# A change to a kernel

A Trainium2 kernel in Tile. Each change is traced through the code before it is run; then its result is given, and at the end why.

## The inputs

The reference program's inputs, by name, type and shape:

~~~text
L0_attn_x: float32 [1, 2048, 512]
L0_attn_w_qkv: float32 [512, 1536]
L0_attn_w_out: float32 [512, 512]
L0_attn_q_gain: float32 [16]
L0_ffn_gate_w: float32 [512, 8]
L0_ffn_w_gate: float32 [8, 512, 352]
L0_ffn_w_up: float32 [8, 512, 352]
L0_ffn_w_down: float32 [8, 352, 512]
L0_ffn_sw_gate: float32 [512, 704]
L0_ffn_sw_up: float32 [512, 704]
L0_ffn_sw_down: float32 [704, 512]
~~~

## The kernel

This version passes the check below. Parts that the changes do not touch are left out, as marked.

~~~python
from contextlib import ExitStack
import numpy as np
import concourse.bass as bass
import concourse.tile as tile
from concourse import mybir
from concourse.masks import make_causal_mask, make_identity
from concourse._compat import with_exitstack
F32 = mybir.dt.float32
AF = mybir.ActivationFunctionType
ALU = mybir.AluOpType
AX = mybir.AxisListType
PSUM = bass.MemoryType.PSUM
P = 128
S = 2048
DM = 512
NH = 16
HD = 32
NC = DM // P
QB = 512
NB = S // QB
NT = S // P
TPB = QB // P
NE = 8
HE = 352
EPS_QK = 1e-6
EPS_LN = 1e-5
MASKED = -1e30
GAIN_MAX = 40.0
def rope_table():
    half = HD // 2
    inv_freq = np.float32(10000.0) ** (-np.arange(half, dtype=np.float32) / np.float32(half))
    theta = np.arange(S, dtype=np.float32)[:, None] * inv_freq[None, :]
# ... lines 33 to 39 stand in the diff
        tc.tile_pool(name="fconst", bufs=1) as fc,
        tc.tile_pool(name="f1", bufs=1) as f1,
        tc.tile_pool(name="f2", bufs=2) as f2,
        tc.tile_pool(name="f3", bufs=3) as f3,
        tc.tile_pool(name="fps_s", bufs=2, space=PSUM) as ps_s,
        tc.tile_pool(name="fps_av", bufs=1, space=PSUM) as ps_av,
        tc.tile_pool(name="fps_m", bufs=3, space=PSUM) as ps_m,
    ):
        ones = fc.tile([P, 32], F32, name="ones")
        nc.gpsimd.memset(ones, 1.0)
        KV, Q, PR = 7, 4, 3
        taken = [0]
        def carve(n, c):
            taken[0] += n
            return mem[:, taken[0] - n : taken[0]].rearrange("p (c m) -> p c m", c=c)
        k_at = [carve(QB, TPB) for _ in range(KV)]
        v_at = [carve(QB, TPB) for _ in range(KV)]
        q_at = [carve(QB, 1)[:, 0, :] for _ in range(Q)]
        qk_at = [carve(2 * QB, TPB) for _ in range(2)]
        pr_at = [carve(4 * QB, 4) for _ in range(PR)]
# ... lines 60 to 74 stand in the diff
        def later(k, what):
            due.setdefault(now[0] + k, []).append(what)
        def x_transposed(t):
            def step():
                pst = psum(f"fps_xT{t}")
                for c in range(NC):
                    nc.tensor.transpose(pst[:, c * P : (c + 1) * P], xs[t][:, c * P : (c + 1) * P], ident)
                nc.scalar.copy(xT[:, t, :], pst)
            return [step]
        def qkv(u, tl):
            g, b = divmod(u, NB)
            t = b * TPB + tl
            ps = []
            def part(cs):
                if not ps:
                    ps.append(psum(f"fps_qkv{u}_{tl}")[:, 0 : 3 * P].rearrange("p (s m) -> p s m", s=3))
                for c in cs:
                    nc.tensor.matmul(
                        ps[0],
# ... lines 94 to 100 left out
            def second():
                part((2, 3))
                nc.scalar.copy(qk_at[u % 2][:, tl, :].rearrange("p (s m) -> p s m", s=2), ps[0][:, 0:2, :])
                nc.scalar.copy(v_at[u % KV][:, tl, :], ps[0][:, 2, :])
                if tl == TPB - 1:
                    norm_rope(u)
            return [first, second]
        def norm_rope(u):
# ... lines 109 to 112 left out
            rn = small.tile([P, 2 * NH], F32, tag="rn", name=f"frn{u}")
            rn4 = rn.rearrange("p (t s h) -> p t s h", t=TPB, s=2)
            half = HD // 2
            rot = qk.rearrange("p t (a d) -> p t a d", d=2 * HD)
            t1, t2 = rot[:, :, :, 0:half], rot[:, :, :, half:HD]
            tiles = rope_sb[:, b * TPB : (b + 1) * TPB, :]
            cos = tiles[:, :, 0:half].unsqueeze(2).to_broadcast([P, TPB, 4, half])
            sin = tiles[:, :, half:HD].unsqueeze(2).to_broadcast([P, TPB, 4, half])
# ... lines 121 to 126 left out
            seed = []
            def roots():
                seed.append(inv_sqrt_seed(nc, small, rn, EPS_QK, f"frn{u}"))
            def scale():
                inv_sqrt_step(nc, small, rn, rn, EPS_QK, seed[0], f"frn{u}")
# ... lines 132 to 153 left out
            for what, k in zip(steps, (0, 0, 1, 1, 2, 2) if u < NB else (1, 2, 3, 4, 5, 6)):
                later(k, what)
            for s in range(2):
                shorts.append((now[0] + (3 if u < NB else 8), qk_transposed(u, s), u))
        ready = set()
        EARLY = 2
        def qk_transposed(u, s):
            def step():
                psr = psum(f"fps_qkT{u}_{s}")
                for tl in range(TPB):
                    nc.tensor.transpose(
                        psr[:, tl * P : (tl + 1) * P], qk_at[u % 2][:, tl, s * P : (s + 1) * P], ident
# ... lines 166 to 177 left out
        def project(t):
            ps = []
            def part(gs):
                if not ps:
                    ps.append(psum(f"fps_o{t}"))
                for g in gs:
                    nc.tensor.matmul(
                        ps[0], xs[t][:, g * P : (g + 1) * P], wo_sb[:, g, :], start=(g == 0), stop=(g == NC - 1)
                    )
            def first():
                part((0, 1))
            def second():
                part((2, 3))
                r = res.pop(t)
                nc.vector.tensor_tensor(r, ps[0], r, ALU.add)
                stats = small.tile([P, 6], F32, tag="ln_stats", name=f"fstats{t}")
                nc.vector.bn_stats(stats, r)
# ... lines 195 to 210 stand in the diff
                psx = psum(f"fps_x1T{t}")
                for c in range(NC):
                    nc.tensor.transpose(psx[:, c * P : (c + 1) * P], xs[t][:, c * P : (c + 1) * P], ident)
                x1T = x1T_at[t]
                nc.scalar.copy(x1T, psx)
                x1T_done(t, x1T)
                if t % TPB == TPB - 1:
                    shorts.insert(0, (now[0] + 1, gates(t // TPB), None))
            return step
        def gates(b):
            def back(by_e):
                def step():
                    pl = psum(f"fps_logits{b}")[:, 0:P]
# ... lines 224 to 228 left out
            def step():
                pg = psum(f"fps_gate{b}")[:, 0:P]
                for c in range(NC):
                    for i in range(TPB):
                        nc.tensor.matmul(
                            pg[32 * i : 32 * i + 32, :],
# ... lines 235 to 239 left out
                by_e = f2.tile([P, QB], F32, tag="y", name=f"fby_e{b}")[:, 0:P]
                nc.scalar.copy(by_e, pg)
                shorts.insert(0, (now[0] + 1, back(by_e), None))
            return step
        units = [(g, b, kt) for g in range(NC) for b in range(NB) for kt in range(TPB * (b + 1))]
        NU = len(units)
# ... lines 246 to 249 left out
        def offset(n):
            g, b, kt = units[n]
            return max(0, kt * P - b * QB)
        pss = {}
        def scores(n):
# ... lines 255 to 257 left out
            pss[n] = [ps_s.tile([P, 2, QB], F32, tag="s", name=f"fps_s{n}_{j}") for j in range(2)]
# ... lines 259 to 280 left out
        def sums(n):
# ... lines 282 to 286 left out
            if kt == 1:
                accs[g, b] = (
                    f2.tile([P, 3, QB], F32, tag="acc3", name=f"facc3_{g}_{b}"),
                    f2.tile([P, 1, QB], F32, tag="acc1", name=f"facc1_{g}_{b}"),
# ... lines 291 to 298 left out
        def values(n):
# ... lines 300 to 302 left out
            if kt == 0:
                avs[g, b] = ps_av.tile([P, QB], F32, tag="av", name=f"fps_av{g}_{b}")
# ... lines 305 to 309 left out
                    start=(kt == 0),
                    stop=(kt == TPB * b + TPB - 1),
                )
            if kt == TPB * b + TPB - 1:
                y = f2.tile([P, QB], F32, tag="y", name=f"fy{g}_{b}")
                nc.scalar.copy(y, avs.pop((g, b)))
                shorts.insert(0, (now[0] + 1, normalize(g, b, y), None))
        def normalize(g, b, y):
            def step():
                pm = psum(f"fps_sum{g}_{b}")
                for i in range(4):
                    acc = accs[g, b][i // 3]
# ... lines 322 to 336 stand in the diff
                        fetch(0)
                        fetch(1)
                    queue.extend((None, project(b * TPB + tl)) for tl in range(TPB))
            return step
        x1T_at = [x1T_kept[:, t * DM : (t + 1) * DM] for t in range(NT // 2)]
        passing = [a.rearrange("p t m -> p (t m)")[:, i : i + DM] for i in (0, DM) for a in qk_at]
        x1T_at += [passing[t % 4] for t in range(NT // 2, NT)]
        queue, shorts, read = [], [], []
        running = []
        def may_start(u, n):
            if u is None:
                return True
            old = u - KV
            return (u < 2 or (u - 2, 1) in ready) and (old < 0 or n - 2 > last_of[old // NB * NB + NB - 1])
        def long_step(n):
            if not running:
                if not queue or not may_start(queue[0][0], n):
                    return False
                running.extend(queue.pop(0)[1])
            running.pop(0)()
            if not running and not read and (not queue or queue[0][0] is None):
                read.append(n)
                x_is_read()
            return True
# ... lines 361 to 367 left out
        with tc.manual_schedule():
            tiles = [(u, tl) for u in range(NB) for tl in range(TPB)]
# ... lines 370 to 372 left out
                for step in qkv(*tiles[i]):
                    step()
            for i in range(2):
                x_transposed(i)[0]()
            for i in range(EARLY * TPB):
                now[0] = i - EARLY * TPB
                tile_step(i)
                for what in due.pop(now[0], []):
                    what()
                for _ in range(2):
                    short_step(now[0])
            scores_idle[0] = False
# ... lines 385 to 390 stand in the diff
                scores_idle[0] = n >= NU
                if n < NU:
                    g, b, kt = units[n]
                    if kt == 0:
                        assert {(g * NB + b, 0)} <= ready, (n, g, b)
                    if kt == b * TPB:
                        assert {(g * NB + b, 1)} <= ready, (n, g, b)
                    scores(n)
                    exps(n, 0)
                    exps(n, 1)
                    causal(n)
                if 0 <= n - 1 < NU:
                    sums(n - 1)
                if n < NT - EARLY * TPB:
# ... lines 405 to 418 stand in the diff
I32 = mybir.dt.int32
BF16 = mybir.dt.bfloat16
def load_expert(nc, dst, g_src, u_src, d_src):
    n = NC * HE
    full = HE // P
    nc.sync.dma_start(dst[:, 0:n].rearrange("p (c h) -> p c h", c=NC), g_src.rearrange("(c p) h -> p c h", p=P))
    nc.sync.dma_start(dst[:, n : 2 * n].rearrange("p (c h) -> p c h", c=NC), u_src.rearrange("(c p) h -> p c h", p=P))
    d = dst[:, 2 * n :].rearrange("p (c m) -> p c m", c=3)
    nc.sync.dma_start(d[:, 0:full, :], d_src[0 : full * P, :].rearrange("(c p) m -> p c m", p=P))
    nc.sync.dma_start(d[0 : HE - full * P, full, :], d_src[full * P : HE, :])
def inv_sqrt(nc, pool, dst, src, eps, name):
    n = src.shape[-1]
    y = pool.tile([P, n], F32, tag=f"is_y{n}", name=f"{name}_y")
    w = pool.tile([P, n], F32, tag=f"is_w{n}", name=f"{name}_w")
    nc.vector.tensor_scalar(src, src, eps, None, ALU.add)
    nc.vector.tensor_scalar(y.bitcast(I32), src.bitcast(I32), -0.5, float(0x5F3759DF), ALU.mult, ALU.add)
    for i in range(3):
        nc.vector.tensor_tensor(w, src, y, ALU.mult)
        nc.vector.scalar_tensor_tensor(w, w, -0.5, y, ALU.mult, ALU.mult)
        nc.vector.scalar_tensor_tensor(dst if i == 2 else y, w, 1.5, y, ALU.add, ALU.mult)
def inv_sqrt_seed(nc, pool, src, eps, name):
    n = src.shape[-1]
    y = pool.tile([P, n], F32, tag=f"is_y{n}", name=f"{name}_y")
    nc.scalar.activation(y, src, AF.Ln, bias=eps)
    nc.scalar.activation(y, y, AF.Exp, scale=-0.5)
    return y
def inv_sqrt_step(nc, pool, dst, src, eps, y, name):
    n = src.shape[-1]
    w = pool.tile([P, n], F32, tag=f"is_w{n}", name=f"{name}_w")
    nc.vector.scalar_tensor_tensor(w, src, eps, y, ALU.add, ALU.mult)
    nc.vector.scalar_tensor_tensor(w, w, -0.5, y, ALU.mult, ALU.mult)
    nc.vector.scalar_tensor_tensor(dst, w, 1.5, y, ALU.add, ALU.mult)
def shared_parts(shared):
    full = 2 * HE // P * P
    cut = lambda lo, n, c: shared[:, lo : lo + n].rearrange("p (c h) -> p c h", c=c)
    n = NC * full
    return cut(0, n, NC), cut(n, n, NC), cut(2 * n, NC * P, NC), cut(2 * n + NC * P, (full // P + 1) * DM, full // P + 1)
def load_shared_expert(nc, shared, sw_gate, sw_up, sw_down):
    wg, wu, wm, wd = shared_parts(shared)
    full = 2 * HE // P * P
    half = P // 2
    by_chunk = lambda a: a.rearrange("(c p) h -> p c h", p=P)
    nc.sync.dma_start(wg, by_chunk(sw_gate[:, 0:full]))
    nc.sync.dma_start(wu, by_chunk(sw_up[:, 0:full]))
    nc.sync.dma_start(wm[:, :, 0:half], by_chunk(sw_gate[:, full:]))
    nc.sync.dma_start(wm[:, :, half:], by_chunk(sw_up[:, full:]))
# ... lines 465 to 470 stand in the diff
        for t in range(NT):
            pst = ps_gl.tile([P, DM], F32, tag="x", name=f"ps_glT{t}")
            for c in range(NC):
                nc.tensor.transpose(pst[:, c * P : (c + 1) * P], xs[t][:, c * P : (c + 1) * P], ident)
            x1T = x1T_place(t)
            nc.scalar.copy(x1T, pst)
            x1T_done(t, x1T)
            pg = ps_gl.tile([P, NE], F32, tag="g", name=f"ps_gl{t}")
            for c in range(NC):
                nc.tensor.matmul(pg, x1T[:, c * P : (c + 1) * P], gw[:, c, 0:NE], start=(c == 0), stop=(c == NC - 1))
            nc.vector.tensor_copy(logits[:, t, :], pg)
def sparse_moe(tc, big, shared, xs, ident, logits, w_gate, w_up, w_down, x1d, x1Td, x1T_kept, yd, accd, out):
    nc = tc.nc
    NHC = (HE + P - 1) // P
    widths = [min(P, HE - c * P) for c in range(NHC)]
    with (
        tc.tile_pool(name="mconst", bufs=1) as mc,
        tc.tile_pool(name="m1", bufs=1) as m1,
        tc.tile_pool(name="m2", bufs=2) as m2,
        tc.tile_pool(name="m4", bufs=4) as m4,
        tc.tile_pool(name="m5", bufs=5) as m5,
        tc.tile_pool(name="ps_x", bufs=1, space=PSUM) as ps_x,
        tc.tile_pool(name="ps_gu", bufs=2, space=PSUM) as ps_gu,
        tc.tile_pool(name="ps_h", bufs=1, space=PSUM) as ps_h,
        tc.tile_pool(name="ps_d", bufs=2, space=PSUM) as ps_d,
    ):
        ones = mc.tile([P, P], F32, name="mones")
        nc.gpsimd.memset(ones, 1.0)
        lent_early = big[:, 5 * EW + NT // 2 * DM : 6 * EW]
        before = big[:, 3 * EW + 2 * NT * NTILES :][:, 0:P]
        nc.gpsimd.affine_select(before, ones, [[1, P]], ALU.is_gt, 0.0, base=0, channel_multiplier=-1)
# ... lines 502 to 508 left out
        after = 3 * EW + 2 * NT * NTILES
        places_i = big[:, after + P : after + 2 * P].bitcast(I32)
        nc.gpsimd.iota(places_i, [[1, P]], base=0, channel_multiplier=0)
        places = lent_early[:, 0:P]
        nc.vector.tensor_copy(places, places_i)
        row_i = m1.tile([P, 1], I32, name="row_i")
        nc.gpsimd.iota(row_i, [[0, 1]], base=0, channel_multiplier=1)
        row = mc.tile([P, 1], F32, name="row_number")
        nc.vector.tensor_copy(row, row_i)
        tile_no = places[:, 0:NT]
        at_place = big[:, 4 * EW : 4 * EW + NT * P].bitcast(BF16).rearrange("p (k t m) -> p k t m", k=2, t=NT)
        at_tile = big[:, 3 * EW : 3 * EW + 2 * NT * NTILES].bitcast(BF16)
        at_tile = at_tile.rearrange("p (k t d i) -> p k t d i", k=2, t=NT, d=2)
        rows_of = mc.tile([P, NTILES], I32, name="rows_of")
        taken = [(NE - 1) * EW]
# ... lines 524 to 534 stand in the diff
            stats = m2.tile([P, 6], F32, tag="ln_stats", name=f"stats{name}")
            nc.vector.bn_stats(stats, src)
            mv = m2.tile([P, 2], F32, tag="ln_mv", name=f"mv{name}")
            nc.vector.bn_aggr(mv, stats)
            rstd = m2.tile([P, 1], F32, tag="ln_rstd", name=f"rstd{name}")
            inv_sqrt(nc, m2, rstd, mv[:, 1:2], EPS_LN, f"ln{name}")
            nc.vector.tensor_scalar(dst, src, mv[:, 0:1], rstd, ALU.subtract, ALU.mult)
        def by_expert(name):
            return lent(NT * NE).rearrange("p (t e) -> p t e", t=NT)
        sc = by_expert("sc")
        def wide(a):
            return a.unsqueeze(2).to_broadcast([P, NT, NE])
        def reduced(src, op, name):
# ... lines 548 to 553 left out
        nc.vector.reciprocal(rsum, reduced(sc, ALU.add, "lsum"))
# ... lines 555 to 560 left out
        for k in range(2):
# ... lines 562 to 568 left out
            hots.append(hot)
            tops.append(top)
# ... lines 571 to 585 left out
        slot, start = (lent(2 * NT).rearrange("p (k t) -> p k t", k=2) for _ in range(2))
        def place():
# ... lines 588 to 629 left out
            nc.vector.tensor_scalar(table, expert, float(EW), None, ALU.mult)
        def place_choice(k):
            for t in range(0, NT, TPB):
                few = slice(t, t + TPB)
                nc.vector.tensor_tensor(
                    at_place[:, k, few, :],
                    slot[:, k, few].unsqueeze(2).to_broadcast([P, TPB, P]),
                    places.unsqueeze(1).to_broadcast([P, TPB, P]),
                    ALU.is_equal,
                )
            low, high = at_tile[:, k, :, 0, :], at_tile[:, k, :, 1, :]
            full = [P, NT, NTILES]
            nc.vector.tensor_tensor(
                low, start[:, k, :].unsqueeze(2).to_broadcast(full), tile_starts.unsqueeze(1).to_broadcast(full), ALU.is_equal
            )
            nc.gpsimd.tensor_tensor(high, low, tile_no.unsqueeze(2).to_broadcast(full), ALU.mult)
            nc.vector.tensor_scalar(low, low, row, None, ALU.mult)
        def locate():
            pl = ps_x.tile([P, 2 * NTILES], F32, tag="x", name="ps_rows_of")
            for k in range(2):
                for t in range(NT):
                    nc.tensor.matmul(
                        pl,
                        at_place[:, k, t, :],
                        at_tile[:, k, t, :, :].rearrange("p d i -> p (d i)"),
                        start=(k == 0 and t == 0),
                        stop=(k == 1 and t == NT - 1),
                    )
            tiles_of = lent(NTILES)
            nc.vector.tensor_scalar(tiles_of, pl[:, NTILES:], float(P), None, ALU.mult)
            nc.vector.tensor_tensor(rows_of, pl[:, 0:NTILES], tiles_of, ALU.add)
        def load_routed(e):
# ... lines 662 to 668 stand in the diff
                a = x1T_kept[:, b * BT * DM : (b + 1) * BT * DM]
            else:
                n = b - NBL // 2
                a = spare[:, 0 : BT * DM] if n == 0 else big[:, (n - 1) * BT * DM : n * BT * DM]
            return a
        def read_block(b):
# ... lines 675 to 713 stand in the diff
            for tl, pd in enumerate(pds):
                for j in range(CH - 1):
                    nc.tensor.matmul(
                        pd, hid[:, j, tl * P : (tl + 1) * P], wd[:, j, :], start=(j == 0), stop=False
                    )
            for tl, pd in enumerate(pds):
                rows = slice(tl * P // 2, (tl + 1) * P // 2)
                nc.tensor.matmul(
                    pd, hid[rows, CH - 1, tl * P : (tl + 1) * P], wd[rows, CH - 1, :], start=False, stop=True
                )
            for tl, pd in enumerate(pds):
                done(b * BT + tl, pd)
        DIRECT = 2 * BT
        def row_of(t):
            if t < DIRECT:
                held[t] = xs[t]
            else:
                held[t] = m5.tile([P, DM], F32, tag="row", name=f"x1_{t}")
                nc.sync.dma_start(held[t], x1d[t * P : (t + 1) * P, :])
        def first_done(t, pd):
            x1 = held.pop(t)
# ... lines 735 to 744 left out
        def transposed(i):
            src = fetched.pop(i)
# ... lines 747 to 749 left out
            xT = m2.tile([P, NC, P], F32, tag="xT", name=f"xT{i}")
            nc.any.tensor_copy(xT, pst)
            return xT
        def hidden_transposed(i, h):
# ... lines 754 to 756 left out
            hT = m2.tile([P, NHC, P], F32, tag="hT", name=f"hT{i}")
# ... lines 758 to 760 left out
        def down(i, hT, at_e):
            pd = ps_d.tile([P, DM], F32, tag="d", name=f"ps_dr{i}")
            for c, w in enumerate(widths):
                nc.tensor.matmul(
                    pd,
                    hT[:w, c, :],
                    big[:w, bass.ds(at_e + (2 * NC * HE + c * DM), DM)],
# ... lines 768 to 773 left out
        def with_experts(t, acc):
            for k in range(2):
                y = m4.tile([P, DM], F32, tag="y", name=f"y{k}_{t}")
# ... lines 777 to 783 left out
        def read_rows(b):
            for t in range(b * BT, (b + 1) * BT):
                row_of(t)
            for t in range(b * BT - HALF, (b + 1) * BT - HALF):
                held[t] = m5.tile([P, DM], F32, tag="row", name=f"old{t}")
                nc.sync.dma_start(held[t], accd[t * P : (t + 1) * P, :])
        def early_rows(t):
            with_experts(t, held[t])
        def old_rows(t):
            acc = held.pop(t)
            with_experts(t, acc)
            finish(t, acc)
        def second_done(t, pd):
            acc = held.pop(t)
            nc.vector.tensor_tensor(acc, pd, acc, ALU.add)
# ... lines 799 to 821 stand in the diff
            xT = transposed(0)
            shared_down(NBL // 2 - 1, first_done)
            read_block(NBL // 2)
            def routed(todo, first_xT):
                prev, xT = None, first_xT
                for i in todo:
                    if i + 3 in todo:
                        fetch(i + 3)
                    at_e = nc.tensor.value_load(table[0:1, i : i + 1], min_val=0, max_val=(NE - 1) * EW)
                    for kind, at in (("g", 0), ("u", NC * HE)):
                        ps = ps_gu.tile([P, HE], F32, tag=kind, name=f"ps_{kind}r{i}")
                        for c in range(NC):
                            nc.tensor.matmul(
                                ps,
                                xT[:, c, :],
                                big[:, bass.ds(at_e + (at + c * HE), HE)],
# ... lines 838 to 840 left out
                        if kind == "g":
                            h = m2.tile([P, HE], F32, tag="h", name=f"h{i}")
                            nc.scalar.activation(h, ps, AF.Silu)
# ... lines 844 to 847 left out
                        else:
                            nc.vector.tensor_tensor(h, ps, h, ALU.mult)
# ... lines 850 to 855 left out
            shared_up(NBL // 2, 0)
# ... lines 857 to 859 left out
        with tc.If(needed > 0), in_order():
            for i in range(USUAL, NTILES):
                fetch(i)
            last = routed(range(USUAL, NTILES), transposed(USUAL))
            hT = hidden_transposed(last[0], last[1])
            down(last[0], hT, last[2])
        with in_order():
            work = {}
            for b in range(NBL // 2, NBL):
                first = b * BT
                work[b] = [lambda t=first + k: early_rows(t) for k in range(BT)]
                work[b] += [lambda t=first - HALF + k: old_rows(t) for k in range(BT)]
            for b in range(NBL // 2, NBL):
                for j in range(CH):
                    if (b, j) != (NBL // 2, 0):
                        shared_up(b, j)
                    if j == 0:
                        if b > NBL // 2:
                            shared_down(b - 1, second_done)
                        read_rows(b)
                        if b + 1 < NBL:
                            read_block(b + 1)
                    elif work[b]:
                        work[b].pop(0)()
            shared_down(NBL - 1, second_done)
def general_attention(tc, mem, more, x1d, xs, wq_sb, wo_sb, gain, rope_sb, ident, pow_mh, layer_norm, small):
    nc = tc.nc
    with (
        tc.tile_pool(name="aconst2", bufs=1) as ac,
        tc.tile_pool(name="pp", bufs=6) as pp,
        tc.tile_pool(name="ps_s", bufs=5, space=PSUM) as ps_s,
        tc.tile_pool(name="ps_av", bufs=1, space=PSUM) as ps_av,
        tc.tile_pool(name="ps_m", bufs=2, space=PSUM) as ps_m,
    ):
        mask = ac.tile([P, P], F32, name="mask")
        make_causal_mask(nc, mask, MASKED)
        kT, vn = ([
            mem[:, (i * NB + b) * NC * QB : (i * NB + b + 1) * NC * QB].rearrange("p (c m) -> p c m", c=NC)
            for b in range(NB)
        ] for i in range(2))
        def turn(at, n, t, w):
            return more[:, at + t % n * w : at + (t % n + 1) * w]
        sq_at = mem[:, 2 * NB * NC * QB : 2 * NB * NC * QB + 2 * DM]
        qks, qTs = {}, {}
        def qkv(t):
            b, tl = divmod(t, TPB)
            pst = ps_m.tile([P, QB], F32, tag="m", name=f"ps_xT{t}")
            for c in range(NC):
                nc.tensor.transpose(pst[:, c * P : (c + 1) * P], xs[t][:, c * P : (c + 1) * P], ident)
            xT = turn(0, 2, t, DM).rearrange("p (c m) -> p c m", c=NC)
            nc.vector.tensor_copy(xT.rearrange("p c m -> p (c m)"), pst)
            qk = turn(2 * DM, 2, t, 2 * DM)
            for s in range(3):
                psq = ps_m.tile([P, QB], F32, tag="m", name=f"ps_qkv{t}_{s}")
# ... lines 914 to 921 left out
                dst = qk[:, s * DM : (s + 1) * DM] if s < 2 else vn[b][:, tl, :]
# ... lines 923 to 925 left out
            rn = small.tile([P, 2 * NH], F32, tag="rn", name=f"rn{t}")
# ... lines 927 to 934 left out
            half = HD // 2
            even = qk.rearrange("p (h r d) -> p h r d", r=2, d=HD)[:, :, 0, :]
            t1, t2 = even[:, :, 0:half], even[:, :, half:HD]
            cos = rope_sb[:, t, 0:half].unsqueeze(1).to_broadcast([P, NH, half])
            sin = rope_sb[:, t, half:HD].unsqueeze(1).to_broadcast([P, NH, half])
# ... lines 940 to 947 left out
        def qk_transposed(t):
            b, tl = divmod(t, TPB)
            qk = qks.pop(t)
            qTs[t] = turn(6 * DM, 3, t, DM).rearrange("p (c m) -> p c m", c=NC)
            for s, dst in ((0, qTs[t]), (1, kT[b][:, :, tl * P : (tl + 1) * P])):
                psr = ps_m.tile([P, NC, P], F32, tag="m", name=f"ps_qkT{t}_{s}")
# ... lines 954 to 958 left out
        def probabilities(t, g, i):
            b, tl = divmod(t, TPB)
            r = slice(32 * i, 32 * i + 32)
            if i == 0:
                sums[t, g] = small.tile([P, 4, NB], F32, tag="sums", name=f"sums{t}_{g}")
            mx = small.tile([P, NB], F32, tag="mx", name=f"mx{t}_{g}_{i}")
            st = []
            for j in range(b + 1):
                w = QB if j < b else (tl + 1) * P
                ps = ps_s.tile([P, QB], F32, tag="s", name=f"ps_s{t}_{g}_{i}_{j}")
                nc.tensor.matmul(
                    ps[:, :w], qTs[t][r, g, :], kT[j][r, g, :w], start=True, stop=(j < b)
                )
                if j == b:
                    nc.tensor.matmul(ps[:, w - P : w], ident, mask, start=False, stop=True)
                nc.vector.tensor_reduce(
                    mx[:, j : j + 1], ps[:, :w], AX.X, ALU.max, negate=(b == 0)
                )
                st.append((ps, w))
            negmax = mx[:, 0:1]
            if b > 0:
                nm = small.tile([P, 1], F32, tag="nm", name=f"nm{t}_{g}_{i}")
# ... lines 981 to 983 left out
            for j, (ps, w) in enumerate(st):
                e = pp.tile([P, QB], F32, tag="p", name=f"p{t}_{g}_{i}_{j}")
                nc.scalar.activation(
                    e[:, :w], ps[:, :w], AF.Exp, bias=negmax, accum_out=sums[t, g][:, i, j : j + 1]
                )
                pr.append((e, w))
            return t, g, i, pr
        def values(t, g, i, pr):
            b, tl = divmod(t, TPB)
            h = 4 * g + i
            if i == 0:
                avs[t, g] = ps_av.tile([P, P], F32, tag="av", name=f"ps_av{t}_{g}")
            av = avs[t, g]
            for j, (e, w) in enumerate(pr):
                pm = ps_m.tile([P, QB], F32, tag="m", name=f"ps_pT{t}_{g}_{i}_{j}")
                for at in range(0, w, P):
                    nc.tensor.transpose(pm[:, at : at + P], e[:, at : at + P], ident)
                pT = pp.tile([P, QB], F32, tag="pT", name=f"pT{t}_{g}_{i}_{j}")
                nc.any.tensor_copy(pT[:, :w], pm[:, :w])
# ... lines 1003 to 1012 left out
            if g == 0:
                yT[t] = turn(9 * DM, 2, t, DM).rearrange("p (c m) -> p c m", c=NC)
            sm = sums.pop((t, g))
            rec = small.tile([P, 4], F32, tag="rec", name=f"rec{t}_{g}")
            if b > 0:
                nc.vector.tensor_reduce(rec, sm[:, :, : b + 1], AX.X, ALU.add)
                nc.vector.reciprocal(rec, rec)
            else:
                nc.vector.reciprocal(rec, sm[:, :, 0])
            wide = small.tile([P, 4, HD], F32, tag="wide", name=f"wide{t}_{g}")
            nc.gpsimd.tensor_copy(wide, rec.unsqueeze(2).to_broadcast([P, 4, HD]))
            pm = ps_m.tile([P, QB], F32, tag="m", name=f"ps_rec{t}_{g}")
            nc.tensor.transpose(pm[:, 0:P], wide.rearrange("p h d -> p (h d)"), ident)
            recT = small.tile([P, P], F32, tag="recT", name=f"recT{t}_{g}")
            nc.any.tensor_copy(recT, pm[:, 0:P])
            nc.vector.tensor_tensor(yT[t][:, g, :], avs.pop((t, g)), recT, ALU.mult)
        def project(t):
            y = yT.pop(t)
            po = ps_m.tile([P, QB], F32, tag="m", name=f"ps_o{t}")
# ... lines 1032 to 1040 left out
        last = None
        for t in range(NT):
            if t + ahead < NT:
                qkv(t + ahead)
            for g in range(NC):
                for i in range(4):
                    now = probabilities(t, g, i)
                    if last is not None:
                        values(*last)
                    last = now
# ... lines 1051 to 1054 left out
        values(*last)
# ... lines 1056 to 1073 left out
):
    nc = tc.nc
    const = ctx.enter_context(tc.tile_pool(name="const", bufs=1))
    small = ctx.enter_context(tc.tile_pool(name="small", bufs=4))
# ... lines 1078 to 1082 left out
    big = const.tile([P, NE * EW], F32, name="big")
    shared = const.tile([P, 2 * EW], F32, name="shared")
    logits = const.tile([P, NT, NE], F32, name="logits")
    taken = [NE * EW]
    def carve(n):
        taken[0] -= n
        return big[:, taken[0] : taken[0] + n]
    xa = carve(NT * DM).rearrange("p (t m) -> p t m", t=NT)
    xs = [xa[:, t, :] for t in range(NT)]
    dram = ctx.enter_context(tc.tile_pool(name="dram", bufs=1, space=bass.MemoryType.DRAM))
    x1d = dram.tile([S, DM], F32, name="x1d")
    x1Td = dram.tile([P, NT // 2 * DM], F32, name="x1Td")
    yd = dram.tile([NTILES * P, DM], F32, name="yd")
    accd = dram.tile([S // 2, DM], F32, name="accd")
    x1T_kept = big[:, 5 * EW : 5 * EW + NT // 2 * DM]
    def x1T_done(t, a):
        n = t - NT // 2
        if n >= 0:
            nc.sync.dma_start(x1Td[:, n * DM : (n + 1) * DM], a)
    def layer_norm(dst, src):
        stats = small.tile([P, 6], F32, tag="ln_stats", name="ln_stats")
        nc.vector.bn_stats(stats, src)
        mv = small.tile([P, 2], F32, tag="ln_mv", name="ln_mv")
        nc.vector.bn_aggr(mv, stats)
        rstd = small.tile([P, 1], F32, tag="ln_rstd", name="ln_rstd")
# ... lines 1108 to 1113 stand in the diff
        gain = ac.tile([P, NH], F32, name="gain")
        nc.sync.dma_start(gain, q_gain.partition_broadcast(P))
        wq_sb = [carve(3 * DM) for _ in range(NC)]
        def load_x(b):
            for t in range(b * TPB, (b + 1) * TPB):
                nc.sync.dma_start(xs[t], x[0, t * P : (t + 1) * P, :])
        def load_w(g):
            cols = slice(g * P, (g + 1) * P)
            for c in range(NC):
                nc.sync.dma_start(
                    wq_sb[c].rearrange("p (s m) -> p s m", s=3)[:, :, cols],
                    w_qkv[c * P : (c + 1) * P, :].rearrange("p (s m) -> p s m", s=3)[:, :, cols],
                )
# ... lines 1127 to 1142 left out
        mem = big[:, 0 : taken[0]]
        gabs = ac.tile([P, NH], F32, name="gabs")
        nc.vector.scalar_tensor_tensor(gabs, gain, -1.0, gain, ALU.mult, ALU.max)
        neg_gmax = ac.tile([P, 1], F32, name="neg_gmax")
        nc.vector.tensor_reduce(neg_gmax, gabs, AX.X, ALU.max, negate=True)
        small_gain = ac.tile([P, 1], F32, name="small_gain")
        nc.vector.tensor_scalar(small_gain, neg_gmax, -GAIN_MAX, None, ALU.is_ge)
        choice = ac.tile([P, 1], mybir.dt.int32, name="choice")
        nc.vector.tensor_copy(choice, small_gain)
        bounded = nc.values_load(
            choice[0:1, 0:1], min_val=0, max_val=1, skip_runtime_bounds_check_because="it is a comparison"
        )
        with tc.If(bounded > 0) as branch:
# ... lines 1156 to 1162 stand in the diff
            load_shared()
            def x1T_place(t):
# ... lines 1165 to 1170 stand in the diff
    "L0_attn_w_qkv",
    "L0_attn_w_out",
    "L0_attn_q_gain",
    "L0_ffn_gate_w",
    "L0_ffn_w_gate",
    "L0_ffn_w_up",
    "L0_ffn_w_down",
    "L0_ffn_sw_gate",
    "L0_ffn_sw_up",
    "L0_ffn_sw_down",
]
_OUTS = [((1, S, DM), "float32")]
def kernel(**inputs):
# ... lines 1184 to 1192 left out
    for name, a in given.items():
        arrays[f"in_{name}_dram"] = a
        args.append(
            nc.dram_tensor(f"in_{name}_dram", a.shape, _mybir.dt.from_np(a.dtype), kind="ExternalInput").ap()
        )
    for i, (shape, dtype) in enumerate(_OUTS):
        dt = _mybir.dt.from_np(_np.dtype(dtype))
        args.append(nc.dram_tensor(f"out_{i}_dram", shape, dt, kind="ExternalOutput").ap())
# ... lines 1201 to 1205 left out
~~~

## The check

Each version is built for the chip and then run in the instruction-level simulator with its race detector on. The run must end, and the outputs must be finite and agree with the reference within bounds. A version can fail by a data race, a semaphore race, a deadlock, NaN or inf, wrong values, a read of memory that it has not written, or a refusal by the build. The simulator fills memory that was never written with NaN and refuses most reads of bytes that still belong to an earlier tile. Tile gives a tile its slot at its first write; tiles of one tag take their slots in the order in which the code first writes them, while other ready work may be reordered; a deadlock over slots is found when the kernel is built. The race detector takes semaphore waits and drains, with what follows from them, as order. Queue order serves between TensorE's matmuls and transposes, except in the row-tile case below; on another engine it does not order a compute instruction's write after an earlier compute instruction's read, whatever the distance. It also counts as data races, when nothing orders them, two engines on one PSUM bank and 32-partition quadrant, reads included; two matmuls from different row tiles of one tiling mode into one bank and quadrant; and two Pool instructions in which different Q7 cores both read or both write the same 16 partitions, the cores being counted from each operand's start partition. A wait on an engine's compute instruction covers its earlier compute instructions. Most reads of SBUF or PSUM bytes last written under another tensor's name are refused, padding included.

## Change 1, to the kernel above

~~~diff
--- before.py
+++ after.py
@@ -33,7 +33,7 @@
     return np.concatenate([np.cos(theta), np.sin(theta)], axis=1).astype(np.float32)
 def fast_attention(
     tc, mem, xT, xa, x, x1d, wq_sb, wo_sb, gain, rope_sb, gw, logits, ident, neg_gmax, small, x_is_read,
-    x1T_kept, x1T_done,
+    x1T_kept, x1T_done, more_pieces,
 ):
     nc = tc.nc
     with (
@@ -60,15 +60,12 @@
         sq_at = carve(2 * QB, 4)
         xs = [xa[:, t, :] for t in range(NT)]
         scores_idle = [True]
-        lone = [0, None]
+        turn = [0]
         def psum(name):
             if scores_idle[0]:
-                lone[0] += 1
-                if lone[0] % 7 in (3, 5):
-                    lone[1] = ps_s.tile([P, 2, QB], F32, tag="s", name=name)
-                    return lone[1][:, 0, :]
-                if lone[0] % 7 in (4, 6):
-                    return lone[1][:, 1, :]
+                turn[0] += 1
+                if turn[0] % 5 in (2, 4):
+                    return ps_s.tile([P, 2, QB], F32, tag="s", name=name)[:, 0, :]
             return ps_m.tile([P, QB], F32, tag="m", name=name)
         due = {}
         now = [0]
@@ -195,16 +192,23 @@
                 mv = small.tile([P, 2], F32, tag="ln_mv", name=f"fmv{t}")
                 nc.vector.bn_aggr(mv, stats)
                 seed = []
+                last = now[0] + 1 >= NU
                 def normed():
                     rstd = small.tile([P, 1], F32, tag="ln_rstd", name=f"frstd{t}")
-                    inv_sqrt_step(nc, small, rstd, mv[:, 1:2], EPS_LN, seed[0], f"fln{t}")
+                    if last:
+                        inv_sqrt(nc, small, rstd, mv[:, 1:2], EPS_LN, f"fln{t}")
+                    else:
+                        inv_sqrt_step(nc, small, rstd, mv[:, 1:2], EPS_LN, seed[0], f"fln{t}")
                     nc.vector.tensor_scalar(xs[t], r, mv[:, 0:1], rstd, ALU.subtract, ALU.mult)
                     nc.sync.dma_start(x1d[t * P : (t + 1) * P, :], xs[t])
                     shorts.append((now[0] + 1, gate_transposed(t), None))
                     if t + 2 < NT:
                         fetch(t + 2)
-                later(1, lambda: seed.append(inv_sqrt_seed(nc, small, mv[:, 1:2], EPS_LN, f"fln{t}")))
-                later(2, normed)
+                if last:
+                    normed()
+                else:
+                    later(1, lambda: seed.append(inv_sqrt_seed(nc, small, mv[:, 1:2], EPS_LN, f"fln{t}")))
+                    later(2, normed)
             return [first, second]
         def gate_transposed(t):
             def step():
@@ -322,15 +326,21 @@
                     nc.tensor.matmul(pm[32 * i : 32 * i + 32, :], ones, acc[:, i % 3, :], start=True, stop=True)
                 del accs[g, b]
                 rec = f1.tile([P, QB], F32, tag="rec", name=f"frec{g}_{b}")
+                if now[0] >= NU:
+                    nc.vector.reciprocal(rec, pm)
+                    later(1, lambda: divide(rec, 1.0))
+                    return
                 nc.scalar.activation(rec, pm, AF.Ln)
                 nc.scalar.activation(rec, rec, AF.Exp, scale=-1.0)
-                later(1, lambda: divide(rec, pm))
-            def divide(rec, pm):
+                later(1, lambda: refine(rec, pm))
+            def refine(rec, pm):
                 nc.vector.tensor_tensor(pm, pm, rec, ALU.mult)
                 nc.vector.scalar_tensor_tensor(rec, pm, -2.0, rec, ALU.add, ALU.mult)
+                divide(rec, -1.0)
+            def divide(rec, sign):
                 by_tile = lambda a: a.rearrange("p (t m) -> p t m", t=TPB)
                 nc.vector.scalar_tensor_tensor(
-                    xa[:, b * TPB : (b + 1) * TPB, g * P : (g + 1) * P], by_tile(y), -1.0, by_tile(rec), ALU.mult, ALU.mult
+                    xa[:, b * TPB : (b + 1) * TPB, g * P : (g + 1) * P], by_tile(y), sign, by_tile(rec), ALU.mult, ALU.mult
                 )
                 if g == NC - 1:
                     if b == 0:
@@ -385,6 +395,7 @@
             for u in range(NB, NC * NB):
                 for tl in range(TPB):
                     queue.append((u, qkv(u, tl)))
+            fillers = more_pieces(psum, [mem[:, i * QB : i * QB + W] for i in (2, 3)])
             n = 0
             while n < NU + 2 or queue or running or shorts or due:
                 now[0] = n
@@ -405,14 +416,21 @@
                     tile_step(n + EARLY * TPB)
                 else:
                     long_step(n)
+                    if n >= NU:
+                        long_step(n)
                 if 0 <= n - 2 < NU:
                     values(n - 2)
                 for what in due.pop(n, []):
                     what()
+                if n - NU in (0, 7, 8, 9):
+                    fillers.pop(0)()
                 short_step(n)
                 if n >= NU:
                     short_step(n)
+                if n - NU in (2, 3):
+                    fillers.pop(0)()
                 n += 1
+            assert not fillers
 EW = 2 * NC * HE + 3 * DM
 NTILES = (2 * S + NE * (P - 1)) // P
 USUAL = 2 * S // P + NE // 2
@@ -465,6 +483,37 @@
     nc.sync.dma_start(wd[:, 0 : full // P, :], by_chunk(sw_down[0:full, :]))
     for rows in (slice(0, half), slice(half, P)):
         nc.sync.dma_start(wd[rows, full // P, :], sw_down[full:, :])
+CH = (2 * HE + P - 1) // P
+BT = 2
+W = BT * P
+def hidden(a):
+    return a.rearrange("p (c m) -> p c m", c=CH)
+def shared_up_piece(nc, shared, x, hid, j, psum, act):
+    wg, wu, wm, _ = shared_parts(shared)
+    x = x.rearrange("p (t c m) -> p t c m", t=BT, c=NC)
+    def product(tag, w, lo):
+        ps = psum(tag)
+        for c in range(NC):
+            nc.tensor.matmul(
+                ps.rearrange("p (t m) -> p t m", t=BT),
+                w[:, c, lo : lo + P],
+                x[:, :, c, :],
+                start=(c == 0),
+                stop=(c == NC - 1),
+            )
+        return ps
+    if j < CH - 1:
+        pg = product("g", wg, j * P)
+        nc.scalar.activation(act, pg, AF.Silu)
+        pu = product("u", wu, j * P)
+        nc.vector.tensor_tensor(hid[:, j, :], pu, act, ALU.mult)
+    else:
+        half = P // 2
+        pm = product("u", wm, 0)
+        nc.scalar.activation(act[half:, :], pm[:half, :], AF.Silu)
+        nc.vector.tensor_tensor(hid[0:half, j, 0:P], pm[half:, 0:P], act[half:, 0:P], ALU.mult)
+        nc.vector.tensor_tensor(hid[half:, j, P:], pm[half:, P:], act[half:, P:], ALU.mult)
+HID0 = 2 * EW - CH * W
 def gate_logits(tc, xs, gw, logits, ident, x1T_place, x1T_done):
     nc = tc.nc
     with tc.tile_pool(name="ps_gl", bufs=2, space=PSUM) as ps_gl:
@@ -524,11 +573,6 @@
         def lent(n):
             taken[0] += n
             return big[:, taken[0] - n : taken[0]]
-        CH = 6
-        BT = 2
-        W = BT * P
-        def hidden(a):
-            return a.rearrange("p (c m) -> p c m", c=CH)
         hid_lent = [hidden(lent(CH * W)) for _ in range(2)]
         spare = m1.tile([P, CH * W], F32, name="spare")
         def layer_norm(dst, src, name):
@@ -662,7 +706,7 @@
             load_expert(nc, big[:, e * EW : (e + 1) * EW], w_gate[e], w_up[e], w_down[e])
         HALF = NT // 2
         NBL = NT // BT
-        wg, wu, wm, wd = shared_parts(shared)
+        wd = shared_parts(shared)[3]
         hids, held = {}, {}
         def block_of_x(b):
             if b < NBL // 2:
@@ -675,39 +719,19 @@
             n = b - NBL // 2
             nc.sync.dma_start(block_of_x(b), x1Td[:, n * BT * DM : (n + 1) * BT * DM])
         def hid_of(b):
+            if b == 0:
+                return hidden(big[:, HID0 : HID0 + CH * W])
             if b == NBL // 2 - 1:
                 return hidden(spare[:, :])
             if b < NBL // 2:
                 return hid_lent[b % 2]
             return hidden(big[:, (3 * BT * DM + b % 2 * CH * W) :][:, 0 : CH * W])
         def shared_up(b, j):
-            x = block_of_x(b).rearrange("p (t c m) -> p t c m", t=BT, c=NC)
-            hid = hid_of(b)
             name = f"s{b}_{j}"
-            def product(tag, w, lo):
-                ps = ps_gu.tile([P, W], F32, tag=tag, name=f"ps_{tag}{name}")
-                for c in range(NC):
-                    nc.tensor.matmul(
-                        ps.rearrange("p (t m) -> p t m", t=BT),
-                        w[:, c, lo : lo + P],
-                        x[:, :, c, :],
-                        start=(c == 0),
-                        stop=(c == NC - 1),
-                    )
-                return ps
-            if j < CH - 1:
-                pg = product("g", wg, j * P)
-                act = m2.tile([P, HE], F32, tag="h", name=f"act{name}")[:, 0:W]
-                nc.scalar.activation(act, pg, AF.Silu)
-                pu = product("u", wu, j * P)
-                nc.vector.tensor_tensor(hid[:, j, :], pu, act, ALU.mult)
-            else:
-                half = P // 2
-                pm = product("u", wm, 0)
-                act = m2.tile([P, HE], F32, tag="h", name=f"act{name}")[:, 0:W]
-                nc.scalar.activation(act[half:, :], pm[:half, :], AF.Silu)
-                nc.vector.tensor_tensor(hid[0:half, j, 0:P], pm[half:, 0:P], act[half:, 0:P], ALU.mult)
-                nc.vector.tensor_tensor(hid[half:, j, P:], pm[half:, P:], act[half:, P:], ALU.mult)
+            def psum(tag):
+                return ps_gu.tile([P, W], F32, tag=tag, name=f"ps_{tag}{name}")
+            act = m2.tile([P, HE], F32, tag="h", name=f"act{name}")[:, 0:W]
+            shared_up_piece(nc, shared, block_of_x(b), hid_of(b), j, psum, act)
         def shared_down(b, done):
             hid = hid_of(b)
             pds = [ps_d.tile([P, DM], F32, tag="d", name=f"ps_ds{b * BT + tl}") for tl in range(BT)]
@@ -799,23 +823,24 @@
             finish(t, acc)
         in_order = lambda: tc.manual_schedule(engines={mybir.EngineType.PE, mybir.EngineType.SP})
         with in_order():
-            loads = {(0, 0): 0, (0, 3): 1, (1, 0): 2, (1, 4): 3, (2, 0): 4, (2, 3): 6, (3, 1): 7, (3, 5): 5}
-            for b in range(NBL // 2):
+            loads = {(1, 0): 0, (1, 1): 1, (1, 3): 2, (2, 4): 3, (2, 5): 4, (3, 0): 6, (3, 2): 7, (3, 5): 5}
+            for tl in range(BT):
+                row_of(tl)
+            for b in range(1, NBL // 2):
                 for j in range(CH):
                     shared_up(b, j)
                     if j == 0:
-                        if b > 0:
-                            shared_down(b - 1, first_done)
+                        shared_down(b - 1, first_done)
                         for tl in range(BT):
                             row_of(b * BT + tl)
                     if (b, j) in loads:
                         load_routed(loads[b, j])
-                    if (b, j) == (0, 3):
+                    if (b, j) == (1, 3):
                         count()
                         place()
-                    if (b, j) in ((0, 4), (1, 0)):
-                        place_choice(b)
-                    if (b, j) == (1, 3):
+                    if (b, j) in ((1, 4), (2, 0)):
+                        place_choice(b - 1)
+                    if (b, j) == (2, 3):
                         locate()
             for i in range(3):
                 fetch(i)
@@ -1108,6 +1133,13 @@
         nc.gpsimd.tensor_scalar(rstd, mv[:, 1:2], EPS_LN, None, ALU.add)
         nc.gpsimd.tensor_tensor(rstd, rstd, pow_mh[:, 0:1], ALU.pow)
         nc.vector.tensor_scalar(dst, src, mv[:, 0:1], rstd, ALU.subtract, ALU.mult)
+    def first_block(psum, acts):
+        def piece(j):
+            return lambda: shared_up_piece(
+                nc, shared, x1T_kept[:, 0 : BT * DM], hidden(big[:, HID0 : HID0 + CH * W]), j,
+                lambda tag: psum(f"ps_{tag}s0_{j}")[:, 0:W], acts[j % 2],
+            )
+        return [piece(j) for j in range(CH)]
     def load_shared():
         load_shared_expert(nc, shared, sw_gate, sw_up, sw_down)
     with tc.tile_pool(name="aconst", bufs=1) as ac, tc.tile_pool(name="asmall", bufs=3) as asmall:
@@ -1156,7 +1188,7 @@
             xT = shared[:, 0 : NT * DM].rearrange("p (t m) -> p t m", t=NT)
             fast_attention(
                 tc, mem, xT, xa, x, x1d, wq_sb, wo_sb, gain, rope_sb, gw, logits, ident, neg_gmax, asmall, load_shared,
-                x1T_kept, x1T_done,
+                x1T_kept, x1T_done, first_block,
             )
         with branch.Else():
             general_attention(tc, mem, shared, x1d, xs, wq_sb, wo_sb, gain, rope_sb, ident, pow_mh, layer_norm, asmall)
@@ -1165,6 +1197,12 @@
                 n = t if t < NT // 2 else t % 4
                 return (x1T_kept if t < NT // 2 else mem)[:, n * DM : (n + 1) * DM]
             gate_logits(tc, xs, gw, logits, ident, x1T_place, x1T_done)
+            with tc.tile_pool(name="ps_first", bufs=4, space=PSUM) as ps_first:
+                for piece in first_block(
+                    lambda name: ps_first.tile([P, QB], F32, tag="f", name=name),
+                    [mem[:, i * QB : i * QB + W] for i in (4, 5)],
+                ):
+                    piece()
     sparse_moe(tc, big, shared, xs, ident, logits, w_gate, w_up, w_down, x1d, x1Td, x1T_kept, yd, accd, out)
 _INS = [
     "L0_attn_x",
~~~

### Trace

1. The diff, in order.
 - `fast_attention` takes `more_pieces`.
 - `psum` now takes one `s` slot per lent tile (turns 2 and 4 of 5) and uses half 0 only.
 - `project` gets `last`: `inv_sqrt` at once, tags `is_y1`, `is_w1`.
 - `normalize` gets `nc.vector.reciprocal(rec, pm)` and a sign for `divide`.
 - The main loop runs two long steps after NU and pops `fillers`.
 - `CH`, `BT`, `W`, `hidden`, `shared_up_piece` and `HID0` move to module level.
 - `hid_of(0)` moves to `big[:, HID0:]`; the `loads` table changes and the `count`/`place`/`locate` points shift by a block.
 - `first_block` is added, and the Else branch runs it with pool `ps_first`.

2. Constants. EW = 2·4·352 + 1536 = 4352, `big` has 34816 columns, CH = 831//128 = 6, W = 256, CH·W = 1536, HID0 = 8704 − 1536 = 7168. The new hid lies in 7168..8704, the end of expert 1's place.

3. What else lives there in the fast branch? The carves of `mem` give k_at 0..3584, v_at 3584..7168, q_at 7168..9216, qk_at 9216..11264, and pr_at from 11264. Hid covers q_at[0..2]. The q index line is left out; with four q places turned by unit, unit 15 has q_at[3] at 8704, just past hid. Moreover the first filler follows `scores(159)` in code, since NU = 4·(4+8+12+16) = 160. All scores are issued by then, so the tracked write-after-read waits cover any index.

4. Do the act buffers hit live keys? They are `mem[:, 1024:1280]` and `mem[:, 1536:1792]`, inside k_at[2] and k_at[3]. `v_at[u % KV]` with KV = 7 puts units 12..15 at 5, 6, 0, 1, and keys have the same count. In any case values(158) and values(159), still to come, read only v_at and pr_at. The acts are written by Silu before their multiply reads them. No live byte is lost.

5. When do the fillers run, and do all six run? `for n - NU in (0,7,8,9)` gives 160, 167, 168, 169; `(2, 3)` gives 162, 163: six, equal to CH. Does the loop reach 169? values(159) is at n = 161 and puts normalize at 162. It calls `later(1, ...)`, so divide runs at 163, after that trip's long steps. With two long steps a trip, projects 12, 13, 14, 15 run at 164..167. Their transposes come at 165..168, `gates(3)` at 169 and `back` at 170. The loop's last trip is about 170, and `assert not fillers` holds. No trip pops an empty list.

6. Are the inputs of piece 0 written by n = 160? It reads `x1T_kept[:, 0:1024]`, the transposes of t = 0, 1. Unit 15 may start when n − 2 > 119, about 122, and its eight steps end near 129. Projects 0..3 then run at about 130..137 and transpose 1 near 136. `x_is_read` is called near 129, so `load_shared` is issued before too. Its DMAs write wg, wu, wm and wd over the old xT bytes under the name `shared`. Both reads are after their writes in code and get waits.

7. Can PSUM slots deadlock? The pools hold 2·2 + 1 + 3 = 8 banks, unchanged. Between project's `first` and `second` one tile is held. At 164..167 both run in one trip, back to back, so nothing is allocated in between. A piece's tiles are read immediately: pg by Silu, pu by the multiply. normalize's pm after NU is read only by `reciprocal` in the same step. Before NU `refine` holds pm over one trip as earlier. In the prologue each lent `s` tile is read by its own step; `scores` sets in after it, needing both slots, and no lent tile still has a reader later in the code. At 160 the last score tiles have been read by the exps of 159. Every allocation follows the last reader of a slot.

8. Arithmetic. The old rec after refine is (pm·rec − 2)·rec, the negated reciprocal, times −1.0. The new one is the reciprocal times 1.0. Equal in sign. `reciprocal` has one PSUM input and an SBUF output, legal for VectorE. In the last four tiles `inv_sqrt` adds eps in place to mv[:, 1:2], which no later line uses; column 0 is kept. Three Newton steps from the bit seed suffice, as in `sparse_moe`. `last` is false for t < 12, since project 11 ends near 155, so their `seed` is filled at later(1) before later(2).

9. `shared_up_piece` shapes. psum gives [P, 512] cut to [P, 256], viewed [P, 2, 128]; the moving operand x[:, :, c, :] is [P, 2, 128]. start at c = 0 clears its own bank, whose tile holds no other group. For j = 5 the halves are hid[0:64, 5, 0:128] and hid[64:, 5, 128:], just what `rows` and `tl` read in `shared_down`. The two SBUF/PSUM inputs are both at partition 64, one of them in PSUM. Legal.

10. The Else branch. `gate_logits` closes its pool, then four one-bank tiles open. x1T_place for t ≥ 8 uses mem 0..2048; acts are 2048..2304 and 2560..2816. `load_shared()` stands before the pieces, and x1T_kept is written by `gate_logits`. Names repeat between branches, but `layer_norm` already repeats names on every call. The hid is filled on both paths.

11. Does anything overwrite hid(0) before `shared_down(0)`? At (1, 0) shared_down(0) is issued first, then load 0 to 0..4352; load 1 to 4352..8704 comes at (1, 1), after the read, and waits for it. Expert 5's place (21760) loads at (3, 5), after the last `shared_up` of block 3. Load 6 (26112..30464) overlaps xs[0..3], last used by first_done of block 1 at (2, 0); it comes at (3, 0). Load 7 (30464 up) holds hid_lent; block 2's reader is at (3, 0), the load at (3, 2). Loads 3 and 4 at (2, 4), (2, 5) follow `locate` at (2, 3), which reads at_tile and at_place there. place_choice gets 0 at (1, 4) and 1 at (2, 0), both after `place` at (1, 3). Some lines in `sparse_moe` are left out; the printed scratch used before `shared_down(0)` is above 3·EW.

12. `held[0]`, `held[1]` are set by the new `row_of` loop before shared_down(0) pops them. `wd` remains bound by `shared_parts(shared)[3]`; wg, wu and wm have no remaining user in the printed lines. SBUF does not grow.

13. Data race by bank or by row tile? Each piece has K = 128 and its own bank. The Trainium skill's PSUM page says two engines on one bank and quadrant collide, reads included. The Silu or multiply waits for the group's last matmul through its tile, and the next tile in a slot waits for the reader. That stays closed.

14. Weighing: the riskiest access is the hid(0) written over q_at during the attention tail and kept in expert 1's place. It is closed by the first filler standing after the last scores and by load 1 moved to (1, 1) behind `shared_down(0)`. No printed line leads to a fault; the forecast is a pass, with residual doubt in slot order and unseen lines.

Verdict before the run: it passes the check (chance of passing: 83 in 100).

### Result

The version passed the check. It also gave the right result on a Trainium2 chip.

## Why change 1 passed

A near version produced NaN or inf:

~~~text
NonfiniteError: big_69 has 11 nan elements, 0.11017628205128205%
~~~

From that version to this one:

~~~diff
--- before.py
+++ after.py
@@ -824,5 +824,5 @@
         in_order = lambda: tc.manual_schedule(engines={mybir.EngineType.PE, mybir.EngineType.SP})
         with in_order():
-            loads = {(1, 0): 0, (1, 1): 1, (1, 3): 2, (2, 3): 3, (2, 4): 4, (3, 0): 6, (3, 2): 7, (3, 5): 5}
+            loads = {(1, 0): 0, (1, 1): 1, (1, 3): 2, (2, 4): 3, (2, 5): 4, (3, 0): 6, (3, 2): 7, (3, 5): 5}
             for tl in range(BT):
                 row_of(tl)
~~~

The easiest place to break was the moved `loads` table against the scratch it overwrites. `at_tile` begins at `3 * EW` = 13056, the start of expert 3's place. `at_place` begins at `4 * EW`, the start of expert 4's. `place_choice` fills them at (1, 4) and (2, 0), and `locate()` reads them at (2, 3). In one (b, j) trip `load_routed(loads[b, j])` stands before `locate()`. So `(2, 4): 3, (2, 5): 4` puts both loads after the last read.

The near version had `(2, 3): 3`, and its load 3 preceded `locate()` in the same trip. Tile keeps the order that the code writes between conflicting accesses to the same bytes: the matmuls wait for the DMA and then read expert weights as bf16 pairs. No race arises, only wrong bytes. The message names `big` with 11 NaN, 0.110176 %. That makes 9984 elements, or 128 × 78: one `at_tile[:, k, t, :, :]` operand with 2 · NTILES = 78 columns. Halves of fp32 weights read as bf16 can be NaN patterns; that this produced the 11 is likely. Load 4 already followed `locate()` there. The rule comes from the code's order; the message supports it.

The new hid at 7168 to 8704 is guarded likewise: `shared_down(0)` at (1, 0) precedes load 1 at (1, 1).

The trace in hindsight. The forecast was right. Step 11 decided it: loads 3 and 4 "follow `locate` at (2, 3), which reads at_tile and at_place there". Step 14 ranked the hid under load 1 as riskiest, while the near run shows load 3 to be one trip from failure.

Step 7 is false in "In the prologue each lent `s` tile is read by its own step": `qkv` opens its tile in `first` and copies it out in `second`. Step 4 is false in calling values(158) "still to come": at n = 160 `values(n - 2)` stands before the first `fillers.pop(0)()`, so only values(159) comes after it; no conclusion changes.

Steps 3 and 11 touched left-out lines and said so; step 7 relied on the unprinted `tile_step` for the prologue without saying so. The pass settles the slot order and the filler count for this build; the chip run gave the right result too.

To carry over. When a change shifts a schedule of loads that overwrite borrowed scratch, compare each load with the last reader of the bytes it covers, including the order of calls inside one loop trip, since Tile will faithfully order a load placed too early.
